# A change to a kernel

A Trainium2 kernel in raw Bass. Each change is traced through the code before it is run; then its result is given, and at the end why.

## The inputs

From the reference program:

~~~python
kernel_name = 'mk_gps_d2_gnn_r16_07cff4'
~~~

The reference program's inputs, by name, type and shape:

~~~text
x: float32 [3125, 256]
src: int32 [50000]
dst: int32 [50000]
L0_gnn_weight: float32 [256, 256]
L0_gnn_attn_l: float32 [4, 64]
L0_gnn_attn_r: float32 [4, 64]
L0_mix_w_qkv: float32 [768, 256, 5]
L0_mix_bn_gamma: float32 [768]
L0_mix_bn_beta: float32 [768]
L0_mix_w_dw: float32 [768, 1, 5]
L0_mix_w_pw: float32 [768, 32, 1]
L0_mix_w_res: float32 [256, 512, 1]
L0_mix_b_res: float32 [256]
L0_ffn_W_gat: float32 [256, 16]
L0_ffn_att_src: float32 [4, 4]
L0_ffn_att_dst: float32 [4, 4]
L0_ffn_b_gat: float32 [16]
L0_ffn_ln_gamma: float32 [16]
L0_ffn_ln_beta: float32 [16]
L0_ffn_W1: float32 [4, 256, 512]
L0_ffn_b1: float32 [4, 512]
L0_ffn_W2: float32 [4, 512, 256]
L0_ffn_b2: float32 [4, 256]
L0_ffn_edge_index: int32 [2, 65536]
L1_gnn_W_w: float32 [256, 256]
L1_gnn_W_b: float32 [256]
L1_gnn_a: float32 [256]
L1_mix_Wq: float32 [256, 256]
L1_mix_bq: float32 [256]
L1_mix_Wk: float32 [256, 256]
L1_mix_bk: float32 [256]
L1_mix_Wv: float32 [256, 256]
L1_mix_bv: float32 [256]
L1_mix_Wo: float32 [256, 256]
L1_mix_bo: float32 [256]
L1_mix_W1: float32 [256, 1024]
L1_mix_b1: float32 [1024]
L1_mix_W2: float32 [1024, 256]
L1_mix_b2: float32 [256]
L1_mix_ln1_g: float32 [256]
L1_mix_ln1_b: float32 [256]
L1_mix_ln2_g: float32 [256]
L1_mix_ln2_b: float32 [256]
L1_ffn_Wr: float32 [256, 8]
L1_ffn_W1s: float32 [256, 1024]
L1_ffn_b1s: float32 [1024]
L1_ffn_W2s: float32 [1024, 256]
L1_ffn_b2s: float32 [256]
L1_ffn_W1p: float32 [8, 256, 1024]
L1_ffn_b1p: float32 [8, 1024]
L1_ffn_W2p: float32 [8, 1024, 256]
L1_ffn_b2p: float32 [8, 256]
~~~

## The kernel

This version passes the check below. Parts that the changes do not touch are left out, as marked.

~~~python
import math
import numpy as np
import concourse.bass as bass
from concourse import mybir
from contextlib import ExitStack
FP32 = mybir.dt.float32
FP16 = mybir.dt.float16
BF16 = mybir.dt.bfloat16
I32 = mybir.dt.int32
ALU = mybir.AluOpType
ACT = mybir.ActivationFunctionType
AX = mybir.AxisListType
N = 3125
P = 125
NT = N // P
D = 256
# ... lines 17 to 34 left out
    def sem(self, name):
        self.sems.append(self.nc.alloc_semaphore(name))
        return self.sems[-1]
# ... lines 38 to 59 left out
        lo = self.used
# ... lines 61 to 68 left out
        self.sem, self.all = m.sem(name), 0
# ... lines 70 to 77 left out
    for rows in (slice(0, WHOLE), slice(WHOLE, P)):
# ... lines 79 to 101 left out
    m.X = m.sb("X", [P, NT * D])
    m.ident = m.sb("ident", [128, 128])
    m.ps = [m.keep.enter_context(nc.psum_tensor(f"bank{i}", [128, 512], FP32)) for i in range(8)]
# ... lines 105 to 224 left out
class Gnn0Nodes:
    H, C = 4, 64
# ... lines 227 to 242 left out
    def store(self, sp):
        m, H = self.m, self.H
        rows = m.XN[:, :].rearrange("p (t d) -> p t d", d=D)
        near, own = (x.rearrange("(t p) c -> p t c", p=P) for x in (m.xt_dram, m.al_dram))
        for t in range(0, NT, 5):
            ts = slice(t, t + 5)
# ... lines 249 to 273 left out
    def keep(self, dve, t, unscale):
        m = self.m
        bank = m.ps[4 + t % 4]
# ... lines 277 to 280 left out
class Gnn0Edges:
    H, C, PART = 4, 64, 5
    def __init__(self, m, near):
        H, C = self.H, self.C
# ... lines 285 to 293 left out
        self.rows = [m.sem(f"g0_rows{g}") for g in range(self.parts)]
# ... lines 295 to 310 left out
    def logits(self, dve, g):
        ts = self.of(g)
# ... lines 313 to 325 left out
    def sums(self, dve, g):
        m, H, C, ts = self.m, self.H, self.C, self.of(g)
# ... lines 328 to 346 left out
class LogScale:
    def __init__(self, m):
# ... lines 349 to 352 left out
        self.var_ready, self.root, self.ratio, self.logged, self.scaled = (
            m.sem("l0_" + x) for x in ("var_ready", "root", "ratio", "logged", "scaled"))
# ... lines 355 to 383 left out
    def scale(self, dve):
# ... lines 385 to 424 left out
    def apply(self, dve):
        m = self.m
        tiles(dve, NT, 5, lambda t, j: dve.tensor_scalar(
            m.XN[:, at(t, D)], m.X[:, at(t, D)], self.mean[:, at(t, 1)], self.rstd[:, at(t, 1)],
            ALU.subtract, ALU.mult).then_inc(self.scaled, 1))
OC = 6
def mix0_start(m, placing):
# ... lines 432 to 447 left out
    with nc.Block() as block:
# ... lines 449 to 463 left out
        def _(pe):
            for t in range(NT):
                pe.wait_ge(log.scaled, t + 1)
# ... lines 467 to 527 left out
        def _(act):
# ... lines 529 to 535 left out
            def chunk(c):
                for o in range(OC):
                    act.wait_ge(made, c * OC + o + 1)
                    act.copy(m.QT[:, c * CH + o * N:c * CH + o * N + width(c)], m.ps[o][:, 0:width(c)]).then_inc(copied, 1)
# ... lines 540 to 783 left out
class Placing:
# ... lines 785 to 805 left out
        lo, hi = self.known * BC, blocks * BC
# ... lines 807 to 818 left out
    def load(self, sp, back):
        sp.wait_ge(self.sent, 16 * self.total)
        self.loaded(sp, back, self.rows())
    def add(self, dve, back):
        dve.wait_ge(self.loaded.sem, 16)
        dve.tensor_tensor(back, self.moved[:, :], back, ALU.add)
        dve.drain()
        dve.tensor_scalar(self.ed.other[:, :], back, Sort.MID, None, ALU.add).then_inc(self.added, 1)
def floor_div(dve, q, r, pos, cols):
# ... lines 828 to 834 left out
    last = dve.scalar_tensor_tensor(r, q, -float(cols), pos, ALU.mult, ALU.add)
# ... lines 836 to 867 left out
class Sort:
# ... lines 869 to 903 left out
        self.lo = [halves[:, i * 1024 + 512:(i + 1) * 1024].rearrange("p (t b) -> p t b", b=KB) for i in range(2)]
# ... lines 905 to 973 left out
    def vector_setup(self, dve):
# ... lines 975 to 987 left out
        dve.tensor_scalar(self.val2[:, :, :], twice(ed.other[:, :]), float(N - 1), -self.MID, ALU.min, ALU.add)
        if self.placing is not None:
            p = self.placing
            dve.tensor_scalar(p.val[:, :], ed.other[:, 0:p.total], float(N - 1), -self.MID, ALU.min, ALU.add).then_inc(p.valued, 1)
# ... lines 992 to 1024 left out
        before = self.H3[:, at(t, BC), :]
# ... lines 1026 to 1028 left out
    def vector_choose(self, dve, t, j):
# ... lines 1030 to 1033 left out
        done = dve.tensor_reduce(self.pos[:, at(t, BC)], self.pick[:, :, :], AX.X, ALU.add)
# ... lines 1035 to 1095 left out
    def tensor(self, pe):
# ... lines 1097 to 1115 left out
        for near, far, blocks, first in ((m.ps[6], m.ps[7], self.nm, 0), (m.ps[0], m.ps[1], 2, self.nm)):
            near, far = near[:, 0:self.cols], far[:, 0:self.cols]
            for bank in (near, far):
                pe.matmul(bank, m.zero16[:, 0:128], m.zero16[:, 0:self.cols], start=True, stop=False)
# ... lines 1120 to 1124 left out
            for bank in (near, far):
                last = pe.matmul(bank, m.zero16[:, 0:128], m.zero16[:, 0:self.cols], start=False, stop=True)
# ... lines 1127 to 1138 left out
    def tensor_same(self, pe, t, g, j):
        bank = self.m.ps[g]
# ... lines 1141 to 1143 left out
        pe.matmul(bank[:, :].rearrange("p (c e) -> p c e", c=4), self.m.ident16[:, :],
                  self.m.neg16[:, :].unsqueeze(1).broadcast_to((128, 4, 128)), start=True, stop=False)
        for c in range(4):
            e = (g * 4 + c) * 128
            one = self.oat[j % 4][:, e:e + 128]
            last = pe.matmul(bank[:, c * 128:(c + 1) * 128], one, one, start=False, stop=c == 3)
# ... lines 1150 to 1199 left out
def sort_edges(m, ed, key_in, other_in, line_in, placing):
    with Stage(m):
        s = Sort(m, ed, key_in, other_in, line_in, m.sb, m.sb(ed.tag + "_H", [128, (ed.cols + 1) * KB]), placing)
        x_loaded = Loads(m, "x_loaded")
        with m.nc.Block() as block:
            @block.sync
            def _(sp):
                placing.clear(sp)
                s.sync(sp, lambda sp: x_loaded.nodes(sp, m.X[:, :].rearrange("p (t d) -> p t d", d=D),
# ... lines 1209 to 1227 left out
def nodes_of(table, lo=0):
    return table[lo:lo + N].rearrange("(t p) -> p t", p=P)
# ... lines 1230 to 1235 left out
        self.lo = m.sb(tag + "_lo", [P, NT])
        self.hi = m.sb(tag + "_hi", [P, NT])
        self.has = m.sb(tag + "_has", [P, NT])
class SpreadLogits:
    def __init__(self, m, tag, ed, sp_, table, logits):
# ... lines 1241 to 1249 left out
        self.loads, self.rows, self.back = (Loads(m, tag + x) for x in ("_bounds_loaded", "_rows_placed", "_raw_loaded"))
# ... lines 1251 to 1256 left out
    def reload(self, sp):
        self.back(sp, self.raw, self.placed.rearrange("(p t) h -> p t h", p=128))
    def sync(self, sp):
# ... lines 1260 to 1262 left out
        self.back(sp, self.raw, self.placed.rearrange("(p t) h -> p t h", p=128))
# ... lines 1264 to 1278 left out
    def positions(self, dve):
# ... lines 1280 to 1284 left out
        dve.tensor_scalar(first[:, :], ed.key[:, 0:1], float(N - 1), None, ALU.min)
# ... lines 1286 to 1289 left out
        dve.tensor_scalar(dst[:, :], sp_.has[:, :], -float(4 * E), float(4 * E), ALU.mult, ALU.add)
# ... lines 1291 to 1300 left out
    def spread(self, dve):
        sp_ = self.sp_
        dve.wait_ge(self.back.sem, 16)
# ... lines 1304 to 1325 left out
def join_nodes(m, tag, ed, sp_, H, F, GT, last, result, r_stored, add_nodes, own_e=None, early=None, late=None, then=None):
# ... lines 1327 to 1332 left out
    with Stage(m):
# ... lines 1334 to 1350 left out
        (dg_ready, wide, a_ready, expd, wt_ready, turned, back, summed, row_ready, carried, read, node_ready, idx_ready,
# ... lines 1352 to 1354 left out
        rows = [m.sem(f"{tag}_rows{g}") for g in range(NG)]
        with nc.Block() as block:
# ... lines 1357 to 1375 left out
            def _(dve):
# ... lines 1377 to 1397 left out
                dve.tensor_reduce(row[:, HF + H:W], a[:, :, :], AX.X, ALU.max)
# ... lines 1399 to 1414 left out
                dve.drain().then_inc(back, 1)
# ... lines 1416 to 1420 left out
                for g in range(NG):
                    ts = slice(g * GT, (g + 1) * GT)
                    has = sp_.has[:, ts].unsqueeze(2).broadcast_to((P, GT, H))
                    re = ends[g]
                    dve.wait_ge(carried, (g + 1) * GT)
                    for j in range(0, GT, per_bank):
                        n = min(per_bank, GT - j)
                        bank, lo = in_bank(g * GT + j)
                        rc = m.ps[bank][:P, lo:lo + n * (W + 1)].rearrange("p (t w) -> p t w", w=W + 1)
                        use = rc[:, :, W]
                        js = slice(j, j + n)
# ... lines 1432 to 1447 left out
                    if own_e is not None:
                        dve.tensor_tensor(mx[:, :, :], mx[:, :, :], own_e[:, ts, :], ALU.max)
                        dve.drain()
                        dve.tensor_tensor(ws[:, :, :], own_e[:, ts, :], mx[:, :, :], ALU.subtract)
# ... lines 1452 to 1466 left out
                    def carried_row(j):
                        bank, lo = in_bank(g * GT + j)
                        return m.ps[bank][:P, lo:lo + HF]
                    if own_e is None:
                        add_nodes(dve, ts, lambda j: re[:, j, 0:HF], carried_row, we[:, :, :], wc[:, :, :], den[:, :, :], read)
# ... lines 1472 to 1485 left out
            def _(pe):
# ... lines 1487 to 1495 left out
                pe.wait_ge(back, 1)
# ... lines 1497 to 1502 left out
                for t in range(NT):
                    bank, lo = in_bank(t)
                    if t >= 8 * per_bank:
                        pe.wait_ge(read, t - 8 * per_bank + 1)
                    pe.matmul(m.ps[bank][:P, lo:lo + W + 1], pick[:, t, :], row[:, :], start=True, stop=True
                              ).then_inc(carried, 1)
class GatNodes(NodeProduct):
    H, F = 4, 4
    def __init__(self, m, hg, placing):
        self.placing = placing
        self.back = m.sb("gn_back", [128, COLS0])
        super().__init__(m, "gn", self.H * self.F + 2 * self.H)
        HF, H = self.H * self.F, self.H
        m.gat_src = m.dram("gat_src", [N, HF + H])
        m.gat_dst = m.dram("gat_dst", [N, H])
# ... lines 1518 to 1525 left out
    def store(self, sp):
        m = self.m
        for t in range(0, NT, 5):
            ts = slice(t, t + 5)
            sp.wait_ge(self.kept, t + 5 + 4)
            self.stored.nodes(sp, m.gat_src.rearrange("(t p) c -> p t c", p=P)[:, ts, :], self.hg[:, ts, 0:20])
            self.stored.nodes(sp, m.gat_dst.rearrange("(t p) c -> p t c", p=P)[:, ts, :], self.hg[:, ts, 20:24])
            if t == 10:
                self.placing.load(sp, self.back[:, :])
        sp.wait_ge(self.stored.sem, self.stored.all)
    def after(self, dve):
        self.placing.add(dve, self.back[:, :])
    def prepare(self, dve):
# ... lines 1539 to 1544 left out
        for i in range(2):
            for k in range(K2):
                dve.tensor_reduce(w[:, k, HF + H * i:HF + H * (i + 1)],
                                  self.prod[:, i, k, :].rearrange("p (h c) -> p h c", h=H), AX.X, ALU.add)
# ... lines 1549 to 1551 left out
def gat_edges(m, ed, ex, near, arena, next_edges, next_lists):
# ... lines 1553 to 1559 left out
    with Stage(m):
        last = m.sb("ge_last", [128, W])
# ... lines 1562 to 1567 left out
        with Stage(m):
            s = SpreadLogits(m, "gs", ed, spread, m.gat_dst, dst_logits)
            small = Arena(m.XT, K2 * N)
# ... lines 1571 to 1577 left out
            FIRST = 3
            with nc.Block() as block:
                @block.sync
                def _(sp):
                    def keep(q):
                        cs = slice(*PARTS[q])
# ... lines 1584 to 1603 left out
                def _(pool):
                    def behind(c):
# ... lines 1606 to 1608 left out
                        elif 310 <= c < 330:
                            pool.wait_ge(s1.kept1, 2 + c - 305)
                        elif 360 <= c < 444:
                            pool.wait_ge(s1.masked, 4 + math.floor((c - 353) * 1.14) - 8)
                        elif 456 <= c < 512:
                            pool.wait_ge(s1.used4, 4 + math.floor((c - 449) * 0.67) - 4)
                    def gather(t):
                        if t >= 2:
                            pool.wait_ge(rows[t % 2], 16 * BC * (t // 2))
                        for c in range(t * BC, (t + 1) * BC):
                            if t >= FIRST and c % 2 == 0:
# ... lines 1620 to 1624 left out
                    for t in range(FIRST):
# ... lines 1626 to 1628 left out
                    for t in range(FIRST, nb):
                        gather(t)
                @block.vector
                def _(dve):
# ... lines 1633 to 1678 left out
                    def beside(q):
                        def between(dve, c):
                            if c == 0:
                                scores(q)
                            elif c == 1:
                                maxima(q)
                            elif c == 2:
                                weigh(q)
                            elif c == 3:
                                sums(q, (0, 1))
                            elif c == 4:
# ... lines 1690 to 1767 left out
def top_two(dve, s, E, gt, eq, low, sel, ready=None):
# ... lines 1769 to 1776 left out
    dve.tensor_reduce(sel, gt, AX.X, ALU.add)
    dve.drain()
    dve.tensor_scalar(sel, sel, 1.5, None, ALU.is_lt)
    done = dve.drain()
    if ready is not None:
        done.then_inc(ready, 1)
class Gates0:
    H, E, C = 4, 4, 16
    def __init__(self, m):
# ... lines 1786 to 1788 left out
        self.s, self.sel, self.gate = (m.sb("gt_" + x, [P, NT, E]) for x in ("s", "sel", "gate"))
# ... lines 1790 to 1800 left out
    def vector(self, dve):
# ... lines 1802 to 1823 left out
        dve.tensor_reduce(s[:, :, :], a[:, :, :].rearrange("p t (h e) -> p t e h", h=H), AX.X, ALU.add)
# ... lines 1825 to 1829 left out
        dve.tensor_reduce(tmp[:, :], s[:, :, :], AX.X, ALU.max)
# ... lines 1831 to 1836 left out
        dve.tensor_reduce(tmp[:, :], s[:, :, :], AX.X, ALU.add)
# ... lines 1838 to 1840 left out
        dve.tensor_tensor(self.gate[:, :, :], s[:, :, :], wide, ALU.mult)
# ... lines 1842 to 1847 left out
class ExpertWeights:
    def __init__(self, m, tag, F, ring, place=None):
        FC, self.ring = F // 128, ring
        place = place or m.sb
        self.w1 = [place(f"{tag}_w1_{i}", [128, K2, F]) for i in range(ring)]
        self.w2 = [place(f"{tag}_w2_{i}", [128, FC, D]) for i in range(ring)]
# ... lines 1854 to 1857 left out
    def load(self, sp, e, w1, b1, w2, b2):
# ... lines 1859 to 1862 left out
        sp.dma_start(self.w2[i][:, :, :], w2.rearrange("(k p) d -> p k d", p=128)).then_inc(self.arrived[i], 16)
        sp.dma_start(self.b2[i][:, :], b2.partition_broadcast(P)).then_inc(self.arrived[i], 16)
class Experts0:
    E, FC = 4, 4
    def __init__(self, m, near, arena):
# ... lines 1868 to 1872 left out
        self.rows = arena.all[:P, 0:NT * (D + 4)]
# ... lines 1874 to 1876 left out
        self.back = m.sem("x0_back")
# ... lines 1878 to 1897 left out
    def reload(self, eng, e):
        by_rows(eng, self.place[e], self.y_dram[e], self.back)
    def tensor(self, pe, e):
        m, w, FC = self.m, self.w, self.FC
        pe.wait_ge(w.arrived[e], w.landed[e])
        def body(c, nt):
            for f in range(FC):
                pe.wait_ge(self.acted, c * FC + (e * (NCH + 1) * FC + f + 1))
                for k in range(K2):
                    last = pe.matmul(m.ps[f % 4][:, 0:nt * P], w.w1[e][:, k, f * 128:(f + 1) * 128],
                                     m.XT[:, bass.ds(c * CH + k * N, nt * P)], start=k == 0, stop=k == K2 - 1)
                last.then_inc(self.up, 1)
            pe.wait_ge(self.acted, c * FC + (e * (NCH + 1) * FC + FC + 4))
            for j in range(nt):
                pe.wait_ge(self.kept, c * 4 + (e * NT + j + (2 if j == 0 else 1)))
                for f in range(FC):
                    last = pe.matmul(m.ps[4 + j % 2][:P, 0:D], self.hT[:, f, j * P:(j + 1) * P], w.w2[e][:, f, :],
# ... lines 1915 to 1918 left out
        m, w, FC = self.m, self.w, self.FC
# ... lines 1920 to 1951 left out
class Routes:
    def __init__(self, m, tag, E):
        self.tag, self.E = tag, E
        self.tiles = (2 * N + E * (TS - 1)) // TS
        self.x = m.dram(tag + "_x", [self.tiles * TS, D + 1])
        self.y = m.dram(tag + "_y", [2 * N, D])
        self.zeros = m.zero16[:, :].bitcast(FP32)
        self.cleared = Loads(m, tag + "_cleared")
    def hold(self, m):
        self.slot = m.sb(self.tag + "_slot", [P, 2, NT], I32)
        self.gate = m.sb(self.tag + "_gate", [P, 2, NT])
        self.rows = m.sb(self.tag + "_rows", [128, self.tiles], I32)
    def clear(self, sp):
        x = self.x.rearrange("(p s) d -> p s d", p=128)
# ... lines 1966 to 1972 stand in the diff
        r.hold(m)
        self.w = ExpertWeights(m, "xs", FF, 1)
        self.wr = m.sb("r1_wr", [128, K2, E])
        self.gate, self.sel, self.s = (m.sb("r1_" + x, [P, NT, E]) for x in ("gate", "sel", "s"))
        self.low = m.sb("r1_low", [P, E, E])
        self.tmp = m.sb("r1_tmp", [P, NT])
        self.st = m.sb("ln3_stats", [P, NT * 6])
        self.mean, self.var, self.rstd = (m.sb("ln3_" + x, [P, NT]) for x in ("mean", "var", "rstd"))
        self.count, self.before, self.pos, self.pick = (m.sb("x1_" + x, [128, NT, E]) for x in ("count", "before", "pos", "pick"))
        self.need, self.num, self.rest, self.end = (m.sb("x1_" + x, [128, E]) for x in ("need", "num", "rest", "end"))
# ... lines 1983 to 1985 left out
        self.same = m.sb("x1_same", [128, r.tiles - self.B])
        self.sT = [m.sb(f"xs_hT{i}", [128, FC, CH]) for i in range(2)]
        OB1, OB2 = K2 * FF, K2 * FF + FC + FC * D
        self.O2 = O2 = K2 * FF + FC
        self.rw = [m.sb(f"x1_w{i}", [128, OB2 + D]) for i in range(self.B)]
# ... lines 1991 to 1997 left out
        self.xn = m.scratch[:P, :].rearrange("p (t c) -> p t c", c=D + 1)
# ... lines 1999 to 2006 left out
        self.up, self.acted, self.down, self.read = (m.sem("xs_" + x) for x in ("up", "acted", "down", "read"))
        self.rturned, self.x_ready, self.rup, self.racted, self.rdown, self.y_read, self.y_made = (
            m.sem("x1_" + x) for x in ("rturned", "x_ready", "rup", "racted", "rdown", "y_read", "y_made"))
        self.rise_loaded, self.fall_loaded = ([m.sem(f"x1_{x}{i}") for i in range(self.B)] for x in ("rise_loaded", "fall_loaded"))
        self.x_loaded, self.y_stored = ([m.sem(f"x1_{x}{i}") for i in range(2)] for x in ("x_loaded", "y_stored"))
# ... lines 2012 to 2017 stand in the diff
        with eng.Fori(0, whole) as n:
            for u in range(6):
                body(n, u, 6 * whole)
        for i in range(6 * whole, TL):
            body(0, i, TL)
# ... lines 2023 to 2028 stand in the diff
            def _(sp):
                self.sync(sp)
            @block.gpsimd
            def _(pool):
                self.gpsimd(pool)
# ... lines 2034 to 2042 left out
    def sync(self, sp):
# ... lines 2044 to 2048 left out
        sp.wait_ge(self.first_placed[0], 16 * (NT - 5))
        sp.wait_ge(self.first_placed[1], 16 * 5)
# ... lines 2051 to 2059 left out
        for g in range(NT // self.GROUP):
            ts = slice(g * self.GROUP, (g + 1) * self.GROUP)
            for i in range(2):
                by_rows(sp, self.returned(i, ts.start, self.GROUP), made[i][:, ts, :], self.back[g])
        out = m.io["out"].rearrange("(t p) d -> p t d", p=P)
        x = m.X[:, :].rearrange("p (t d) -> p t d", d=D)
        for g in range(NT // self.GROUP):
            ts = slice(g * self.GROUP, (g + 1) * self.GROUP)
            sp.wait_ge(self.free, g + 1)
            by_rows(sp, out[:, ts, :], x[:, ts, :], self.out_stored)
        sp.wait_ge(self.out_stored, 32 * (NT // self.GROUP))
    def returned(self, i, t, n):
        if i == 0:
            rows = self.m.XN[:, t * D:(t + n) * D]
        elif t < self.HERE:
            rows = self.rw[0][:P, t * D:(t + n) * D]
        else:
            rows = self.rw[1][:P, (t - self.HERE) * D:(t - self.HERE + n) * D]
        return rows.rearrange("p (t d) -> p t d", d=D)
    def gpsimd(self, pool):
        m, r, E, TL = self.m, self.r, self.E, self.r.tiles
        def rise_weights(i):
            pool.indirect_dma_start(out=self.rw[i % self.B][:, 0:self.O2], out_offset=None, in_=m.io["L1_ffn_rise"],
                                    in_offset=bass.IndirectOffsetOnAxis(ap=r.rows[:, i:i + 1], axis=0),
                                    bounds_check=128 * E - 1, oob_is_err=False).then_inc(self.rise_loaded[i % self.B], 16)
        def fall_weights(i):
            pool.indirect_dma_start(out=self.rw[i % self.B][:, self.O2:], out_offset=None, in_=m.io["L1_ffn_fall"],
                                    in_offset=bass.IndirectOffsetOnAxis(ap=r.rows[:, i:i + 1], axis=0),
                                    bounds_check=128 * E - 1, oob_is_err=False).then_inc(self.fall_loaded[i % self.B], 16)
# ... lines 2089 to 2091 left out
        pool.iota(self.xn[:, :, D], [[-P, NT]], base=2 * N, channel_multiplier=-1, allow_small_or_imprecise_dtypes=True)
# ... lines 2093 to 2097 left out
        for g in range(5):
            pool.wait_ge(self.normed, 5 * g + 5)
            x = m.X[:, 5 * g * D:5 * (g + 1) * D].rearrange("p (t d) -> p t d", d=D)
# ... lines 2101 to 2104 left out
        for i in range(self.B):
            rise_weights(i)
            fall_weights(i)
        def scatter(i, t, done):
            pool.indirect_dma_start(out=r.x, out_offset=bass.IndirectOffsetOnAxis(ap=r.slot[:, i, t:t + 1], axis=0),
                                    in_=self.xn[:, t, :], in_offset=None,
                                    bounds_check=TL * TS - 1, oob_is_err=False).then_inc(done, 16)
        late = NT - 5
# ... lines 2113 to 2121 stand in the diff
            for k in ((0, 1) if i == 0 else (i + 1,)):
                if k + self.B < TL:
                    pool.wait_ge(self.racted, (k + 1) * self.FC + 4)
                    rise_weights(k + self.B)
            pool.wait_ge(self.y_made, i + 1)
            if i + self.B < TL:
                fall_weights(i + self.B)
            pool.indirect_dma_start(out=r.y, out_offset=bass.IndirectOffsetOnAxis(ap=self.goal[i % 4][:, 0:1], axis=0),
                                    in_=self.ys[i % 2][:, 0, :], in_offset=None,
                                    bounds_check=2 * N - 1, oob_is_err=False).then_inc(self.y_stored[i % 2], 16)
    def vector(self, dve):
        m, S, TL = self.m, self.S, self.r.tiles
        self.vector_norm(dve)
        self.vector_gates(dve)
        self.vector_routes(dve)
# ... lines 2137 to 2146 stand in the diff
            dve.tensor_copy(self.xT[i % 2][:, :, :], m.ps[6][:, 0:K2 * TS].rearrange("p (k c) -> p k c", k=K2))
            dve.drain().then_inc(self.x_ready, 1)
        dve.sem_inc(self.y_read, 2)
        take(0)
        take(1)
        for i in range(TL):
            if i >= 2:
                dve.wait_ge(self.y_stored[i % 2], 16 * (i // 2))
            if i + 2 < TL:
                take(i + 2)
            dve.wait_ge(self.rdown, i + 1)
# ... lines 2158 to 2184 stand in the diff
        tiles(dve, NT, 5, lambda t, j: dve.bn_stats(self.st[:, at(t, 6)], m.X[:, at(t, D)]))
        dve.drain()
        moments(dve, s3, self.mean[:, :], self.var[:, :], self.tmp[:, :], D).then_inc(self.var_ready, 1)
        dve.wait_ge(self.std_ready, 1)
        dve.reciprocal(self.rstd[:, :], self.var[:, :])
        dve.drain()
        for t in range(NT):
            dve.tensor_scalar(self.xn[:, t, 0:D], m.X[:, t * D:(t + 1) * D], self.mean[:, t:t + 1], self.rstd[:, t:t + 1],
                              ALU.subtract, ALU.mult).then_inc(self.normed, 1)
    def vector_gates(self, dve):
# ... lines 2195 to 2199 left out
        dve.tensor_reduce(tmp[:, :], s[:, :, :], AX.X, ALU.max)
# ... lines 2201 to 2204 left out
        dve.tensor_reduce(tmp[:, :], s[:, :, :], AX.X, ALU.add)
# ... lines 2206 to 2214 left out
        dve.tensor_reduce(tmp[:, :], s[:, :, :], AX.X, ALU.add)
# ... lines 2216 to 2218 left out
        dve.tensor_tensor(self.gate[:, :, :], s[:, :, :], wide, ALU.mult)
        dve.drain()
    def vector_routes(self, dve):
        m, r, E, TL, sel = self.m, self.r, self.E, self.r.tiles, self.sel[:, :, :]
        TOP = float(1 << 15)
        count, before, pos, pick = self.count, self.before, self.pos, self.pick
        need, num, rest, end, slot, row = self.need, self.num, self.rest, self.end, self.slot, self.row
# ... lines 2226 to 2231 left out
        dve.tensor_scalar(need[:, :], before[:, NT - 1, :], float(TS - 1), None, ALU.add)
        dve.drain()
        dve.tensor_tensor(before[:, :, :], before[:, :, :], count[:, :, :], ALU.subtract)
        floor_div(dve, num[:, :], rest[:, :], need[:, :], TS)
        dve.tensor_tensor_scan(end[:, :], m.ones[:, 0:E], num[:, :], 0.0, ALU.mult, ALU.add)
        dve.drain()
        dve.tensor_tensor(rest[:, :], end[:, :], num[:, :], ALU.subtract)
# ... lines 2239 to 2241 left out
        dve.tensor_scalar(rest[:, :], rest[:, :], float(TS), None, ALU.mult)
# ... lines 2243 to 2245 left out
        dve.tensor_tensor(pos[:, :, :], pos[:, :, :], rest[:, :].unsqueeze(1).broadcast_to((128, NT, E)), ALU.add)
        dve.wait_ge(self.lined, 1)
        dve.tensor_tensor(self.same[:, :], row[:, self.B:], row[:, 0:TL - self.B], ALU.is_equal)
# ... lines 2249 to 2251 left out
        dve.scalar_tensor_tensor(row[:, self.B:], self.same[:, :], float(128 * E), row[:, self.B:], ALU.mult, ALU.add)
# ... lines 2253 to 2259 left out
        dve.tensor_reduce(slot[:, 1, :], pick[:P, :, :], AX.X, ALU.max)
        dve.drain()
        dve.tensor_reduce(slot[:, 0, :], before[:P, :, :], AX.X, ALU.max)
# ... lines 2263 to 2267 left out
        for i in range(2):
            dve.tensor_tensor(pick[:P, :, :], p, slot[:, i, :].unsqueeze(2).broadcast_to((P, NT, E)), ALU.is_equal)
            dve.drain()
            dve.tensor_tensor(pick[:P, :, :], pick[:P, :, :], self.gate[:, :, :], ALU.mult)
            dve.drain()
            dve.tensor_reduce(r.gate[:, i, :], pick[:P, :, :], AX.X, ALU.add)
            dve.drain()
    def tensor(self, pe):
        m, w, r, FC, S, E = self.m, self.w, self.r, self.FC, self.S, self.E
        def gates(t):
            pe.wait_ge(self.moved, t + 1)
            for k in range(K2):
                done = pe.matmul(m.ps[7][:P, t * E:(t + 1) * E], m.XT[:, t * P + k * N:(t + 1) * P + k * N], self.wr[:, k, :],
                                 start=k == 0, stop=k == K2 - 1)
            done.then_inc(self.made, 1)
        def up(c):
            n = self.width(c)
            for f in range(FC):
                if c * FC + f >= 4:
                    pe.wait_ge(self.acted, c * FC + f - 3)
                for k in range(K2):
                    done = pe.matmul(m.ps[f % 4][:, 0:n], w.w1[0][:, k, f * 128:(f + 1) * 128],
                                     m.XT[:, c * CH + k * N:c * CH + k * N + n], start=k == 0, stop=k == K2 - 1)
                done.then_inc(self.up, 1)
        def down(c):
# ... lines 2293 to 2302 stand in the diff
        for t in range(NT):
            pe.wait_ge(self.normed, t + 1)
            if t >= 4:
                pe.wait_ge(self.moved, t - 3)
            for k in range(K2):
                done = pe.transpose(m.ps[t % 4][:, k * P:(k + 1) * P], self.xn[:, t, k * 128:(k + 1) * 128], m.ident[:P, :P])
# ... lines 2309 to 2333 left out
        def rise(n, u):
            j, b = u % 2, u % self.B
            pe.wait_ge(self.rise_loaded[b], n * 32 + (16 * (u // self.B) + 16))
            pe.wait_ge(self.x_ready, n * 6 + (u + 1))
            for f in range(FC):
                pe.wait_ge(self.racted, n * (6 * FC) + (u * FC + f + 1))
                for k in range(K2):
                    done = pe.matmul(m.ps[f % 4][:, 0:TS], self.rw1[b][:, k, f * 128:(f + 1) * 128], self.xT[j][:, k, :],
                                     start=k == 0, stop=k == K2 - 1)
                done.then_inc(self.rup, 1)
        def fall(n, u):
            j, b = u % 2, u % self.B
            pe.wait_ge(self.fall_loaded[b], n * 32 + (16 * (u // self.B) + 16))
            pe.wait_ge(self.racted, n * (6 * FC) + (u * FC + FC + 4))
            pe.wait_ge(self.y_read, n * 6 + (u + 1))
# ... lines 2349 to 2359 stand in the diff
            if end < r.tiles or u + 2 < r.tiles:
                turn(n, u + 2)
            fall(n, u)
        self.all_tiles(pe, body)
        up(5)
        up(6)
        pe.wait_ge(self.y_read, r.tiles + 2)
# ... lines 2367 to 2373 stand in the diff
            if c >= 2:
                act.wait_ge(self.down, 4 * (c - 1))
            for f in range(FC):
                act.wait_ge(self.up, c * FC + f + 1)
                act.activation(self.sT[c % 2][:, f, 0:n], m.ps[f % 4][:, 0:n], ACT.Gelu, bias=w.b1[0][:, f:f + 1]
                               ).then_inc(self.acted, 1)
# ... lines 2380 to 2387 left out
        for c in range(self.FIRST):
            hidden(c)
        def body(n, u, end):
            for f in range(FC):
                act.wait_ge(self.rup, n * (6 * FC) + (u * FC + f + 1))
                act.activation(self.hT[u % 2][:, f, :], m.ps[f % 4][:, 0:TS], ACT.Gelu, bias=self.rb1[u % self.B][:, f:f + 1]
                               ).then_inc(self.racted, 1)
        act.sem_inc(self.racted, 4)
# ... lines 2396 to 2401 stand in the diff
    FIRST = 1
    def __init__(self, m, ex, ed):
        self.m, self.ex, self.ed, self.ROW = m, ex, ed, D + 2 * self.H
        self.gates = Gates0(m)
        m.wh_dram = m.dram("wh_dram", [N, D + self.H])
        m.s_dram = m.dram("s_dram", [N, self.H])
# ... lines 2408 to 2421 left out
        self.rows = ex.rows.rearrange("p (t c) -> p t c", c=self.ROW)
# ... lines 2423 to 2429 left out
    def x(self, t):
        return self.m.X[:, t * D:(t + 1) * D]
# ... lines 2432 to 2434 left out
        lo, hi = self.GROUPS[g]
# ... lines 2436 to 2440 left out
    def sync(self, sp):
# ... lines 2442 to 2448 left out
        for i in range(2):
            half = io["L1_gnn_a"][(1 - i) * F:(2 - i) * F].partition_broadcast(128)
            for h in range(H):
                self.loads(sp, self.att[:, i, h * F:(h + 1) * F], half)
# ... lines 2453 to 2456 left out
        for lo, hi in self.GROUPS:
# ... lines 2458 to 2466 left out
        for lo, hi in self.GROUPS:
# ... lines 2468 to 2474 left out
    def prepare(self, dve):
# ... lines 2476 to 2482 left out
        for i in range(2):
            lo = D + H * i
            for k in range(K2):
                dve.tensor_reduce(w[:, k, lo:lo + H], prod[:, i, k, :].rearrange("p (h c) -> p h c", h=H),
                                  AX.X, ALU.add)
            dve.tensor_reduce(bias[:, lo:lo + H], prod[:, i, K2, :].rearrange("p (h c) -> p h c", h=H),
                              AX.X, ALU.add)
        dve.drain().then_inc(self.w_ready, 1)
    def places(self, dve):
# ... lines 2492 to 2496 left out
        dve.scalar_tensor_tensor(self.dst[:, :], self.none[:, :], float(4 * 128 * self.ed.cols), self.bound[:, 0, :],
# ... lines 2498 to 2500 left out
    def vector(self, dve):
        m, gates = self.m, self.gates
        def combine(g):
            lo, hi = self.GROUPS[g]
            if g >= self.FIRST:
                x = self.group(m.X, g)
                for i, e in enumerate((1, 2, 3, 0)):
                    dve.wait_ge(self.gated, 4 * (g - self.FIRST) + i + 1)
# ... lines 2509 to 2511 left out
            for e in (1, 2, 3, 0):
                for t in range(lo, hi):
                    dve.scalar_tensor_tensor(self.x(t), self.y(e, t), gates.gate[:, t, e:e + 1], self.x(t), ALU.mult, ALU.add)
# ... lines 2515 to 2522 left out
        def norm(g):
            ts = slice(*self.GROUPS[g])
            dve.wait_ge(self.std_ready, g + 1)
            dve.reciprocal(self.rstd[:, ts], self.var[:, ts])
            dve.drain()
            dve.scalar_tensor_tensor(self.less[:, ts], self.mean[:, ts], -1.0, self.rstd[:, ts], ALU.mult, ALU.mult
                                     ).then_inc(self.norm_ready, 1)
        def add_rows(g):
            lo, hi = self.GROUPS[g]
            x = self.group(m.X, g).rearrange("p (t d) -> p t d", d=D)
# ... lines 2533 to 2543 left out
        dve.wait_ge(self.ex.back, 32 * self.ex.E)
        last = len(self.GROUPS) - 1
# ... lines 2546 to 2558 left out
    def scalar(self, act):
# ... lines 2560 to 2563 left out
        def gate(g):
            for e in (1, 2, 3, 0):
                for t in range(*self.GROUPS[g]):
                    done = act.activation(self.y(e, t), self.y(e, t), ACT.Identity, scale=self.gates.gate[:, t, e:e + 1])
                done.then_inc(self.gated, 1)
        act.wait_ge(self.ex.back, 32 * self.ex.E)
        act.wait_ge(self.gates.ready, 1)
        gate(self.FIRST)
        for g, (lo, hi) in enumerate(self.GROUPS):
            act.wait_ge(self.var_ready, g + 1)
            act.sqrt(self.var[:, lo:hi], self.var[:, lo:hi]).then_inc(self.std_ready, 1)
            if self.FIRST < g + 2 < len(self.GROUPS):
                gate(g + 2)
            act.wait_ge(self.norm_ready, g + 1)
            for t in range(lo, hi):
                act.activation(m.XN[:, t * D:(t + 1) * D], self.x(t), ACT.Identity, bias=self.less[:, t:t + 1],
                               scale=self.rstd[:, t:t + 1]).then_inc(self.normed, 1)
# ... lines 2581 to 2584 left out
    def tensor(self, pe):
        m = self.m
        for lo, hi in self.GROUPS:
# ... lines 2588 to 2596 left out
            for t in range(lo, hi):
                pe.wait_ge(self.moved, t + 3)
                pe.wait_ge(self.kept, t + 1)
                for k in range(K2):
                    last = pe.matmul(self.row_bank(t), m.XT[:, t * P + k * N:t * P + k * N + P], self.w[:, k, :],
# ... lines 2602 to 2622 left out
def gnn1_edges_mix1(m, ed):
    H, F, cols = 2, 128, ed.cols
    W = D + 2 * H
    with Stage(m):
        spread = Spread(m, "he", ed, H)
        result = m.dram("he_result", [128 * cols, W])
        last = m.sb("he_last", [128, W])
        sums_and_mix1(m, ed, spread, result, last)
        none = m.sb("he_none", [P, NT])
        def add_nodes(dve, ts, re, rc, we, wc, den, read):
            dve.tensor_scalar(none[:, ts], spread.has[:, ts], -1.0, 1.0, ALU.mult, ALU.add)
            dve.drain()
            dve.tensor_tensor(den, den, none[:, ts].unsqueeze(2).broadcast_to((P, ts.stop - ts.start, H)), ALU.add)
# ... lines 2636 to 2641 left out
            for rows, w in ((re, we), (rc, wc)):
                for j in range(ts.stop - ts.start):
                    for h in range(H):
                        lo = (ts.start + j) * D + h * F
                        x = m.X[:, lo:lo + F]
                        done = dve.scalar_tensor_tensor(x, rows(j)[:, h * F:(h + 1) * F], w[:, j, h:h + 1], x,
                                                        ALU.mult, ALU.add)
                    if rows is rc:
                        done.then_inc(read, 1)
                dve.drain()
        join_nodes(m, "hj", ed, spread, H, F, 5, last, result, None, add_nodes)
class Mix1:
    HD = 32
    WORDS = 3720
    def __init__(self, m, hT):
# ... lines 2657 to 2659 left out
        self.w2 = m.sb("m1_w2", [128, FF // 128, D])
        self.bq, self.nbq, self.g1, self.s1 = (m.sb("m1_" + x, [128, K2]) for x in ("bq", "nbq", "g1", "s1"))
        self.b1 = m.sb("m1_b1", [128, FF // 128])
        self.rows = m.sb("m1_rows", [1, 2, D])
# ... lines 2664 to 2685 left out
    def load(self, sp):
# ... lines 2687 to 2690 left out
        for t, name in ((self.wq, "Wq"), (self.wo, "Wo"), (self.w1, "W1"), (self.w2, "W2")):
# ... lines 2692 to 2704 left out
    def keys_tensor(self, pe):
# ... lines 2706 to 2709 left out
        def keys(t):
            if t >= 2:
                pe.wait_ge(self.kx, t - 1)
            for half, w in ((0, self.wk), (1, self.wv)):
                for k in range(K2):
                    last = pe.matmul(m.ps[t % 2][:P, half * D:(half + 1) * D], m.XT[:, k * N + t * P:k * N + (t + 1) * P],
# ... lines 2716 to 2763 left out
def sums_and_mix1(m, ed, spread, result, last):
# ... lines 2765 to 2767 left out
    FC = FF // 128
# ... lines 2769 to 2773 left out
    assert nb == NT
    with Stage(m):
# ... lines 2776 to 2791 left out
        rows, stored = ([m.sem(f"he_{k}{i}") for i in range(R)] for k in ("rows", "stored"))
# ... lines 2793 to 2795 left out
        S = {k: m.sem("m2_" + k) for k in names}
        halves = lambda bank, w: bank.rearrange("p (k c) -> p k c", k=2)[:, :, 0:w]
        two = lambda bank, w, size=CW: halves(bank[:, 0:2 * size], w)
        out_of = lambda bank, j: bank[:P, j * D:(j + 1) * D]
        with nc.Block() as block:
            @block.gpsimd
            def _(pool):
                def behind(c, half, column):
                    if half and column == 4:
                        pool.wait_ge(S["std0"], c + 1)
                    elif half and column == 9:
                        pool.wait_ge(S["y_ready"], c + 1)
                    elif half and column == 13:
                        pool.wait_ge(S["q_phi"], c + 2)
                    elif not half and column == 4:
                        pool.wait_ge(S["o_ready"], c + 2)
                    elif not half and column == 8:
                        pool.wait_ge(S["acted"], c * FC + 2)
                    elif not half and column == 11:
                        pool.wait_ge(S["acted"], c * FC + 4)
                    elif not half and column == 14:
# ... lines 2817 to 2847 left out
            def _(pe):
# ... lines 2849 to 2899 left out
                def down(c):
# ... lines 2901 to 2903 left out
                    for j in range(tiles_of(c)):
# ... lines 2905 to 2909 left out
                        for f in range(FC):
                            done = pe.matmul(out, hT[:, f, j * P:(j + 1) * P], x.w2[:, f, :], start=False, stop=f == FC - 1)
# ... lines 2912 to 2928 left out
            def _(act):
                def weigh(t):
# ... lines 2931 to 2934 left out
                    for c in range(BC):
                        for h in range(H):
                            f = buf[j][:, c, h * F:(h + 1) * F]
                            done = act.activation(f, f, ACT.Copy, scale=e[j][:, c, h:h + 1])
                        done.then_inc(weighted, 1)
                def queries(c):
# ... lines 2941 to 2944 left out
                    for o in range(K2):
                        act.activation(ql[:, o, 0:w], two(m.ps[0], w)[:, o, :], ACT.Relu, bias=x.nbq[:, o:o + 1], scale=-1.0)
# ... lines 2947 to 2949 left out
                    act.activation(ql[:, :, 0:w], ql[:, :, 0:w], ACT.Exp, scale=-1.0).then_inc(S["q_phi"], 1)
# ... lines 2951 to 2956 left out
                def move(c):
                    w = width(c)
                    act.wait_ge(S["y_turned"], c + 1)
                    for k in range(K2):
                        act.activation(yT(c)[:, k, :], two(m.ps[3], w)[:, k, :], ACT.Identity, bias=x.s1[:, k:k + 1],
                                       scale=x.g1[:, k:k + 1])
# ... lines 2963 to 2997 left out
            def _(dve):
                def logits(t):
# ... lines 3000 to 3011 left out
                    for h in range(H):
                        back = mx[:, ::-1, h]
                        dve.tensor_tensor_scan(back, spread.pen[:, lo + 1:hi + 1][:, ::-1], back, -BIG, ALU.add, ALU.max)
# ... lines 3015 to 3021 left out
                def sums(t):
# ... lines 3023 to 3035 left out
                    for h in range(H):
                        f = slice(h * F, (h + 1) * F)
# ... lines 3038 to 3044 left out
                def variance(c, bank, r):
                    nt = tiles_of(c)
                    for j in range(nt):
                        dve.bn_stats(st[:, j, :], out_of(bank, j))
# ... lines 3049 to 3090 left out
                def second_norm(c):
# ... lines 3092 to 3095 left out
                    for j in range(nt):
                        xx = m.X[:, (c * CT + j) * D:(c * CT + j + 1) * D]
# ... lines 3098 to 3125 left out
def program(nc, io, stop=99):
    m = Net(nc, io)
    with m.keep:
# ... lines 3129 to 3133 left out
        m.XT = m.sb("XT", [128, K2 * N])
        routes = Routes(m, "x1", 8)
        with Stage(m):
# ... lines 3137 to 3140 left out
            if stop >= 2:
                with Stage(m):
                    m.QT = m.sb("QT", [128, OC * N])
# ... lines 3144 to 3168 left out
def pack_experts(W1, b1, W2, b2):
    E, _, F = W1.shape
# ... lines 3171 to 3173 left out
def layouts(inputs):
# ... lines 3175 to 3178 left out
    out["first_dst"] = np.ascontiguousarray(dst[:N].reshape(NT, P).T)
    out["first_src"] = np.ascontiguousarray(src[:N].reshape(NT, P).T)
# ... lines 3181 to 3195 left out
def kernel(**inputs):
# ... lines 3197 to 3200 left out
    io = {k: nc.dram_tensor("in_" + k, a.shape, mybir.dt.from_np(a.dtype), kind="ExternalInput").ap()
          for k, a in arrays.items()}
    io["out"] = nc.dram_tensor("out", (N, D), FP32, kind="ExternalOutput").ap()
# ... lines 3204 to 3206 left out
~~~

## The check

Each version is built for the chip and then run in the instruction-level simulator with its race detector on. The run must end, and the outputs must be finite and agree with the reference within bounds. A version can fail by a data race, a semaphore race, a deadlock, NaN or inf, wrong values, a read of memory that it has not written, or a refusal by the build. The simulator fills memory that was never written with NaN and refuses most reads of bytes that still belong to an earlier tile. The race detector takes semaphore waits and drains, with what follows from them, as order. Queue order serves between TensorE's matmuls and transposes, except in the row-tile case below; on another engine it does not order a compute instruction's write after an earlier compute instruction's read, whatever the distance. It also counts as data races, when nothing orders them, two engines on one PSUM bank and 32-partition quadrant, reads included; two matmuls from different row tiles of one tiling mode into one bank and quadrant; and two Pool instructions in which different Q7 cores both read or both write the same 16 partitions, the cores being counted from each operand's start partition. A wait on an engine's compute instruction covers its earlier compute instructions. Most reads of SBUF or PSUM bytes last written under another tensor's name are refused, padding included.

## Change 1, to the kernel above

~~~diff
--- before.py
+++ after.py
@@ -1966,7 +1966,7 @@
         self.cleared(sp, x, self.zeros.unsqueeze(1).broadcast_to((128, self.tiles * TS // 128, D + 1)))
 class Ffn1:
     E, FC, S = 8, FF // 128, TS // 128
-    FIRST, GROUP, HERE, B = 5, 5, 15, 3
+    FIRST, GROUP, HERE, B, SCALED = 5, 5, 15, 3, 2
     def __init__(self, m, r):
         self.m, self.r = m, r
         E, FC, S = self.E, self.FC, self.S
@@ -2012,6 +2012,7 @@
         self.first_placed = [m.sem(f"x1_first_placed{i}") for i in range(2)]
         self.back = [m.sem(f"x1_back{g}") for g in range(NT // self.GROUP)]
         self.free, self.out_stored = m.sem("x1_free"), m.sem("out_stored")
+        self.recoded, self.scaled = m.sem("x1_recoded"), m.sem("x1_scaled")
     def all_tiles(self, eng, body):
         TL = self.r.tiles
         whole = (TL - 2) // 6
@@ -2023,6 +2024,11 @@
     @staticmethod
     def width(c):
         return P * (4 if c < NCH else 1)
+    def shared_out(self, t):
+        bank = 4 + t % 3 if t < 4 * self.FIRST else 4 + t % 4
+        return self.m.ps[bank][:P, 0:D]
+    def shared_out_read(self, t):
+        return t - 2 if t < 4 * self.FIRST else max(t - 3, 4 * self.FIRST)
     def run(self):
         with self.m.nc.Block() as block:
             @block.sync
@@ -2113,9 +2119,7 @@
         for t in range(NT):
             scatter(0, t, self.first_placed[t // late])
         for k, ts in enumerate((slice(0, late), slice(late, NT))):
-            pool.wait_ge(self.first_placed[k], 16 * (ts.stop - ts.start))
-            pool.tensor_scalar(self.xn[:, ts, D], self.xn[:, ts, D], -float(N), None, ALU.add)
-            pool.drain()
+            pool.wait_ge(self.recoded, k + 1)
             for t in range(ts.start, ts.stop):
                 scatter(1, t, self.placed)
         for i in range(TL):
@@ -2137,10 +2141,17 @@
         def add_shared(t):
             x = m.X[:, t * D:(t + 1) * D]
             dve.wait_ge(self.down, t + 1)
-            dve.tensor_tensor(x, m.ps[4 + t % 2][:P, 0:D], x, ALU.add).then_inc(self.read, 1)
+            dve.tensor_tensor(x, self.shared_out(t), x, ALU.add).then_inc(self.read, 1)
+        def recode(k, ts):
+            dve.wait_ge(self.first_placed[k], 16 * (ts.stop - ts.start))
+            dve.tensor_scalar(self.xn[:, ts, D], self.xn[:, ts, D], -float(N), None, ALU.add).then_inc(self.recoded, 1)
         dve.wait_ge(self.biased, 5)
         for t in range(4 * self.FIRST):
             add_shared(t)
+            if t == 7:
+                recode(0, slice(0, NT - 5))
+            elif t == 9:
+                recode(1, slice(NT - 5, NT))
         def take(i):
             dve.wait_ge(self.rturned, i + 1)
             dve.tensor_scalar(self.goal[i % 4][:, :], self.xs[i % 2][:, :, D], -1.0, float(2 * N), ALU.mult, ALU.add)
@@ -2158,27 +2169,31 @@
             dve.tensor_tensor(self.ys[i % 2][:, 0, :], m.ps[4 + i % 2][:, 0:D], self.rb2[i % self.B], ALU.add
                               ).then_inc(self.y_read, 1)
             dve.drain().then_inc(self.y_made, 1)
-        rest = list(range(4 * self.FIRST, NT))
-        for g in range(NT // self.GROUP):
-            if g + 1 == NT // self.GROUP:
-                for t in rest:
-                    add_shared(t)
-                dve.drain()
-            self.add_routed(dve, g)
-            if g > 0:
-                for t in rest[0:2]:
-                    add_shared(t)
-                rest = rest[2:]
+        assert NT - 4 * self.FIRST == self.GROUP
+        last = NT // self.GROUP - 1
+        for g in range(last):
+            self.add_routed(dve, g).then_inc(self.free, 1)
+        add_shared(4 * self.FIRST)
+        dve.drain()
+        self.add_routed(dve, last)
+        for t in range(4 * self.FIRST + 1, NT):
+            add_shared(t)
+        dve.drain().then_inc(self.free, 1)
     def add_routed(self, dve, g):
         lo = g * self.GROUP
         rows = [self.returned(i, lo, self.GROUP) for i in range(2)]
         dve.wait_ge(self.back[g], 64)
         for i in range(2):
-            for j in range(self.GROUP):
-                x = self.m.X[:, (lo + j) * D:(lo + j + 1) * D]
-                dve.scalar_tensor_tensor(x, rows[i][:, j, :], self.r.gate[:, i, lo + j:lo + j + 1], x, ALU.mult, ALU.add)
+            if i == 0 and g >= self.SCALED:
+                dve.wait_ge(self.scaled, g - self.SCALED + 1)
+                x = self.m.X[:, lo * D:(lo + self.GROUP) * D].rearrange("p (t d) -> p t d", d=D)
+                dve.tensor_tensor(x, rows[i], x, ALU.add)
+            else:
+                for j in range(self.GROUP):
+                    x = self.m.X[:, (lo + j) * D:(lo + j + 1) * D]
+                    dve.scalar_tensor_tensor(x, rows[i][:, j, :], self.r.gate[:, i, lo + j:lo + j + 1], x, ALU.mult, ALU.add)
             done = dve.drain()
-        done.then_inc(self.free, 1)
+        return done
     def vector_norm(self, dve):
         m = self.m
         s3 = self.st[:, :].rearrange("p (t s) -> p t s", s=6)
@@ -2293,10 +2308,10 @@
             pe.wait_ge(self.acted, (c + 1) * FC)
             for j in range(4 if c < NCH else 1):
                 t = 4 * c + j
-                if t >= 2:
-                    pe.wait_ge(self.read, t - 1)
+                if t >= 3:
+                    pe.wait_ge(self.read, self.shared_out_read(t))
                 for f in range(FC):
-                    done = pe.matmul(m.ps[4 + t % 2][:P, 0:D], self.sT[c % 2][:, f, j * P:(j + 1) * P], w.w2[0][:, f, :],
+                    done = pe.matmul(self.shared_out(t), self.sT[c % 2][:, f, j * P:(j + 1) * P], w.w2[0][:, f, :],
                                      start=f == 0, stop=f == FC - 1)
                 done.then_inc(self.down, 1)
         pe.wait_ge(self.wr_loaded.sem, 16)
@@ -2349,11 +2364,12 @@
             for f in range(FC):
                 done = pe.matmul(m.ps[4 + j][:, 0:D], self.hT[j][:, f, :], self.rw2[b][:, f, :], start=f == 0, stop=f == FC - 1)
             done.then_inc(self.rdown, 1)
+        pe.wait_ge(self.read, 4 * self.FIRST - 2)
         turn(0, 0)
         pe.wait_ge(self.x_ready, 1)
         turn(0, 1)
+        rise(0, 0)
         pe.wait_ge(self.read, 4 * self.FIRST)
-        rise(0, 0)
         def body(n, u, end):
             if end < r.tiles or u + 1 < r.tiles:
                 rise(n, u + 1)
@@ -2367,7 +2383,7 @@
         down(5)
         down(6)
     def scalar(self, act):
-        m, w, FC, S = self.m, self.w, self.FC, self.S
+        m, w, r, FC, S = self.m, self.w, self.r, self.FC, self.S
         xt = m.XT[:, :].rearrange("p (k n) -> p k n", k=K2)
         def hidden(c):
             n = self.width(c)
@@ -2396,6 +2412,13 @@
         self.all_tiles(act, body)
         for c in range(self.FIRST, NCH + 1):
             hidden(c)
+        for g in range(self.SCALED, NT // self.GROUP):
+            rows = self.returned(0, g * self.GROUP, self.GROUP)
+            act.wait_ge(self.back[g], 64)
+            for j in range(self.GROUP):
+                t = g * self.GROUP + j
+                act.activation(rows[:, j, :], rows[:, j, :], ACT.Copy, scale=r.gate[:, 0, t:t + 1])
+            act.drain().then_inc(self.scaled, 1)
 class NodesBetween:
     H, F = 2, 128
     GROUPS = ((0, 6), (6, 12), (12, 18), (18, 23), (23, 25))
~~~

### Trace

1. Hunks in order.
- a: constant `SCALED = 2`.
- b: semaphores `recoded`, `scaled`.
- c: `shared_out(t)` picks bank 4 + t%3 for t < 20, else 4 + t%4; `shared_out_read(t)` gives the count to wait for on `read`.
- d: Pool drops its wait on `first_placed[k]`, the `tensor_scalar` on `xn[:, ts, D]` and its drain, and waits `recoded >= k+1` instead.
- e: DVE `add_shared` reads `shared_out(t)`; `recode` runs on DVE after t = 7 and t = 9.
- f: the DVE tail is reordered and `free` moves out of `add_routed`; for g >= 2, i = 0, one `tensor_tensor` follows a wait on `scaled`.
- g: PE `down` writes `shared_out(t)` and waits from t >= 3.
- h: PE waits `read >= 18` before `turn(0, 0)`; `rise(0, 0)` moves above `read >= 20`.
- i, j: ACT scales `returned(0, ...)` (XN) in place for g = 2, 3, 4 and increments `scaled`.

2. Banks for t < 20. Tile t shares a bank with t-3. `read` reaches t-2 once `add_shared(t-3)` completes. t = 3: bank 4, wait 1 (tile 0). t = 10: bank 5, wait 8 (tile 7, bank 5). t = 19: bank 5, wait 17 (tile 16, bank 5). Reuse among shared tiles is ordered.

3. Bank 6 is new to this phase (t = 2, 5, ..., 17). Does `turn` overwrite it too early? `take` reads `m.ps[6]`, so `turn` writes it. Tile 17 is read by the 18th `add_shared`, and `pe.wait_ge(self.read, 4 * self.FIRST - 2)` asks for 18. Closed. Whether bank 6 is used earlier in the block, in `vector_routes` (lines 2226 to 2267) or PE lines 2309 to 2333, is not printed; DVE would read it before `add_shared(0)`, while `down` t = 2 carries no `read` wait. Step 4 takes this up.

4. `down(0)` writes t = 0, 1, 2 with only `pe.wait_ge(self.acted, (c + 1) * FC)`. Before, t = 2 waited `read >= 1`, which placed it after all of `vector_routes` on DVE. Now t = 2 writes bank 6 with no order against DVE's routing work. The printed lines show `gates` writing bank 7 and the transposes banks 0 to 3. `count`, `before` and `pos` are [128, NT, E] tiles filled in unprinted lines, and their PSUM bank is not shown. No finding rests on it; it stays a risk.

5. `rise(0, 0)` writes banks 0 to 3 under `racted`, after `read >= 18` and `x_ready >= 1`. DVE runs `take(0)` after all twenty `add_shared`, so `x_ready >= 1` already implies `read` = 20 through the drain in `take`. The move loses no order. `fall(0, 0)` writes bank 4 after `read >= 20`, covering tiles 18 (bank 4) and 19 (bank 5).

6. Banks for t >= 20. t = 20: bank 4, wait max(17, 20) = 20. t = 21: bank 5, 20. t = 22: bank 6, 20. t = 23: bank 7, 20. t = 24: bank 4, wait 21, which is tile 20 read. `pe.wait_ge(self.y_read, r.tiles + 2)` precedes `down(5)` and covers the routed reads of banks 4 and 5. The last `take` precedes the last `y_read` increment on DVE, so bank 6 is covered as well. Bank 7 was read by DVE in the gating phase, long before that increment; any other use by `turn` lies in unprinted lines.

7. `recode` writes `xn[:, ts, D]`. Earlier readers are the `scatter(0, t)` DMAs: the wait is 16·20 = 320 on `first_placed[0]` and 80 on `first_placed[1]`, the full totals of each semaphore (t // 20 is 0 for 20 tiles, 1 for 5). The earlier writer is the Pool `iota`, which the scatters already read, so it is covered through their completion. The increment sits on the instruction itself, and Pool waits 1 then 2 before `scatter(1, t)`. The two increments come from one engine in order. The operand is an fp32 SBUF column of stride 257, legal on VectorE. Neighbouring `add_shared` calls touch X only.

8. Deadlock at `recode`? DVE stalls at t = 7 until the first scatters finish. Pool needs `normed`, the routes (made on DVE before `add_shared`), and its own bias adds on X, which DVE already awaited as `biased >= 5`. None depends on `read`. After it, SP waits `first_placed` and, in unprinted lines, the placing, then `turn` follows PE's `down(4)`, which needs only `read` up to 17. DVE reaches t = 9 with `down` >= 10, from `down(2)`, before any `turn`. No cycle shows.

9. ACT scaling. `returned(0, ...)` is XN columns of tiles 5g to 5g+4. `back[g]` gets 2 × `by_rows`, each two DMAs of 16 (32 per call, matching `32 * (NT // self.GROUP)` on `out_stored`), so 64 is the full count. `r.gate` is written by DVE in `vector_routes` and drained. ACT is ordered after it through `rup`, which follows `x_ready`, which follows on DVE. In-place Copy with a pointer scale matches `weigh`; P = 125 partitions on both operands, SBUF fp32. Each j touches its own columns. The drain carries `scaled`; DVE waits 1, 2, 3 for g = 2, 3, 4. Values: x + gate·row, the same as the old fused form. i = 1 stays unscaled in `rw`.

10. ACT progress: `hidden(5)` waits `down >= 16`, `hidden(6)` waits `down >= 20`, both long met. `back[g]` depends on SP after the routed stores. ACT's `hidden(5)`, `hidden(6)` come before the scaling, so PE's `down(5)` is not held by `back`. If `m.scratch` aliases XN, the loads into XN were already ordered after its readers, and ACT follows the loads.

11. DVE tail. g = 0 to 3: `add_routed` ends in a drain that increments `free` to 1..4. Tiles 0 to 19 already hold the shared term. Then `add_shared(20)` waits `down >= 21`, raising `read` to 21 and releasing t = 24. A drain, then `add_routed(4)` on tiles 20 to 24, ending with a drain, then `add_shared(21..24)` on disjoint columns, and a drain raises `free` to 5. Each of tiles 20 to 24 gets the shared term once. The assert reads 25 - 20 = 5. SP waits `free >= g+1`, total 5. `done.then_inc` on a drain was already the form used.

12. PSUM collisions in the tail: PE writes banks 5, 6, 7 while DVE reads bank 4, and ACT reads banks 0 to 3. The Trainium skill, "PSUM — Partial Sum Buffer", counts only the same bank and quadrant as a collision. Each read waits for `down`, attached to the last matmul, and each group opens with `start=f == 0`.

13. Weighing. Printed lines close every new access. The riskiest visible one is bank 6 shared between `down` and `turn`, closed by `pe.wait_ge(self.read, 4 * self.FIRST - 2)`. The open risk is the unguarded write to bank 6 at t = 2 against unprinted uses, which would be a data race. The forecast is a pass.

Verdict before the run: it passes the check (chance of passing: 66 in 100).

### Result

The version passed the check. It also gave the right result on a Trainium2 chip.

## Why change 1 passed

A near version failed with a data race:

~~~text
PsumBankConflict: PSUM bank conflict (core 0): DVE READ(bank4) and the earlier PE WRITE(bank4) both use PSUM bank 4, partitions 0-31, and nothing orders them: the earlier instruction is PE instruction #9211 and engine DVE is only synchronized with PE instructions through #9195.
Prior Instruction I-23004 :  PE Matmult out=[dt.float32@bank4_set+256:[[512, 125], [1, 256]]] in=[dt.float32@xs_w2_0_set+1792:[[2048, 128], [1, 256]], dt.float32@xs_hT0_set+3750:[[4000, 128], [1, 125]]] start_tensor_calc=False stop_tensor_calc=True tile_size=(128, 128) tile_position=(0, 0)  update:S[xs_down]++1
[cut]
~~~

From that version to this one:

~~~diff
--- before.py
+++ after.py
@@ -2026,6 +2026,8 @@
         return P * (4 if c < NCH else 1)
     def shared_out(self, t):
-        half = t // 2 % 2
-        return self.m.ps[4 + t % 2][:P, half * D:(half + 1) * D]
+        bank = 4 + t % 3 if t < 4 * self.FIRST else 4 + t % 4
+        return self.m.ps[bank][:P, 0:D]
+    def shared_out_read(self, t):
+        return t - 2 if t < 4 * self.FIRST else max(t - 3, 4 * self.FIRST)
     def run(self):
         with self.m.nc.Block() as block:
@@ -2172,6 +2174,8 @@
         for g in range(last):
             self.add_routed(dve, g).then_inc(self.free, 1)
+        add_shared(4 * self.FIRST)
+        dve.drain()
         self.add_routed(dve, last)
-        for t in range(4 * self.FIRST, NT):
+        for t in range(4 * self.FIRST + 1, NT):
             add_shared(t)
         dve.drain().then_inc(self.free, 1)
@@ -2305,6 +2309,6 @@
             for j in range(4 if c < NCH else 1):
                 t = 4 * c + j
-                if t >= 4:
-                    pe.wait_ge(self.read, t - 3)
+                if t >= 3:
+                    pe.wait_ge(self.read, self.shared_out_read(t))
                 for f in range(FC):
                     done = pe.matmul(self.shared_out(t), self.sT[c % 2][:, f, j * P:(j + 1) * P], w.w2[0][:, f, :],
@@ -2361,9 +2365,10 @@
                 done = pe.matmul(m.ps[4 + j][:, 0:D], self.hT[j][:, f, :], self.rw2[b][:, f, :], start=f == 0, stop=f == FC - 1)
             done.then_inc(self.rdown, 1)
+        pe.wait_ge(self.read, 4 * self.FIRST - 2)
         turn(0, 0)
         pe.wait_ge(self.x_ready, 1)
         turn(0, 1)
+        rise(0, 0)
         pe.wait_ge(self.read, 4 * self.FIRST)
-        rise(0, 0)
         def body(n, u, end):
             if end < r.tiles or u + 1 < r.tiles:
~~~

The easiest place to break was the pipelining of the shared outputs, where PE runs ahead of DVE's `add_shared`. The deciding rule comes from the message and from the Trainium skill, "PSUM — Partial Sum Buffer": two engines on one bank and quadrant must be ordered, even on disjoint columns.

The near version put four tiles in two banks, `m.ps[4 + t % 2]` with `half = t // 2 % 2`, and waited `t - 3` from `t >= 4`. That protects the bytes of tile t-4 only. Tile 2 writes the upper half of bank 4 (`bank4_set+256`, from `xs_w2_0` and `xs_hT0`) with no `read` wait, while DVE reads tile 0 in the lower half, having waited only on `down`. Tiles 0 and 2 are likely the pair; the message names no tile.

Here `shared_out` gives each tile in flight its own bank, and for t < 20 `shared_out_read(t)` returns `t - 2`, the read of tile t-3 in that bank. The original kernel held the same reuse with `pe.wait_ge(self.read, t - 1)`.

Two further lines close what the new banks open (removal not run): `pe.wait_ge(self.read, 4 * self.FIRST - 2)` covers tile 17 in bank 6 before `turn`, and `max(t - 3, 4 * self.FIRST)` in `shared_out_read` makes tile 24, which reuses bank 4, wait for `read` to reach 21, the read of tile 20. The early `add_shared(4 * self.FIRST)` only raises that count sooner.

The trace in hindsight. The forecast was right. Step 2 decided it, pairing each tile with t-3 by bank (waits 1, 8, 17 recount); steps 3, 6 and 12 closed bank 6 and the tail.



Steps 3, 4 and 6 left open the uses of banks 6 and 7 in left-out lines; the pass shows no conflict there under the race detector. Step 3 inferred that `turn` writes bank 6 from `take`. Step 8 guessed Pool's bias adds and SP's placing from left-out lines, and step 9 took 32 per `by_rows` from constants. The run ended, which settles the deadlock doubts of steps 8 and 10.

To carry over. When a change lets PE run further ahead of the engine that empties PSUM, pair each matmul output with the previous tile in the same bank and quadrant, not the same columns, and check that its wait counts that tile's read. For each bank newly brought into the rotation, check the wait before its next user.
